# A change to a kernel

A Trainium2 kernel in raw Bass. Each change is traced through the code before it is run; then its result is given, and at the end why.

## The inputs

From the reference program:

~~~python
kernel_name = 'mk_sandwich_d1_jaxref_r8_2fe901'
~~~

The reference program's inputs, by name, type and shape:

~~~text
L0_attn_x: float32 [1, 2048, 128]
L0_attn_Wq: float32 [128, 128]
L0_attn_Wk: float32 [128, 128]
L0_attn_Wv: float32 [128, 128]
L0_attn_gq: float32 [8]
L0_attn_gk: float32 [8]
L0_attn_Wo: float32 [128, 128]
L0_attn_bo: float32 [128]
L0_attn_ln_w: float32 [128]
L0_attn_ln_b: float32 [128]
L0_ffn_ln_gamma: float32 [128]
L0_ffn_ln_beta: float32 [128]
L0_ffn_router_w: float32 [128, 8]
L0_ffn_gate_up_w: float32 [8, 128, 1024]
L0_ffn_down_w: float32 [8, 512, 128]
L0_ffn_shared_gate_up_w: float32 [128, 256]
L0_ffn_shared_down_w: float32 [128, 128]
~~~

## The kernel

This version passes the check below. Parts that the changes do not touch are left out, as marked.

~~~python
from contextlib import ExitStack
import concourse.bass as bass
from concourse import mybir
P = 128
T = 2048
D = 128
H = 16
HD = D // H
SLOTS = 4
G = 4
NG = H // G
TB = 512
SUB = TB // P
NB = T // TB
ST = T // P
E = 8
F = 512
FC = F // P
NQKV = 3 * D + H
NT = 15
NU = NT + 1
WE = 2 * F + FC * D
GS, DS = 3, 5
ROUNDS = NG * ST
LAG = 3
THRESH, SHARP, EPS, NORM_EPS = 0.29514, 15.0, 1e-5, 1e-12
QK_SCALE = 64.0
RSQRT_MAGIC = 1597463007.0
F32 = mybir.dt.float32
F32R = mybir.dt.float32r
F16 = mybir.dt.float16
BF16 = mybir.dt.bfloat16
I32 = mybir.dt.int32
# ... lines 34 to 42 left out
NCONST, NVEC = C_TILE + NT, 5 + HD + 3 * D
K_IDENT, K_UNDER, K_ONES = 0, P, 2 * P
# ... lines 45 to 54 stand in the diff
PROLOGUE = [("tokens", 0), ("project", 0), ("square", 0), ("tokens", 1), ("project", 1), ("high", 0),
            ("square", 1), ("turn", 0), ("tokens", 2), ("rounds", 1), ("high", 1), ("project", 2),
# ... lines 57 to 63 left out
PARTS = [(u, part) for u in range(1, NU) for part in (0, 1, 2)] + [(u, 1) for u in range(NU, NU + LAG)]
CARRIED_PARTS = PARTS[LAST_PART + 1 - FIRST_PART:]
def parts_in(i, k):
    parts = [(i - 1, *CARRIED_PARTS[n])
             for n, at in enumerate(CARRIED) if at == k and i > 1]
    parts += [(i, 0, part) for part, at in SHARED_PARTS.items() if at == k]
    if FIRST_PART <= k <= LAST_PART:
        parts.append((i, *PARTS[k - FIRST_PART]))
    return parts if i > 0 else []
def build(nc, x, wqkv, vecs, consts, ident16, wo, router, gu, down, out):
    ctx = ExitStack()
    with ctx:
        def sb(name, shape, dt=F32):
            return ctx.enter_context(nc.sbuf_tensor(name, shape, dt))
        def sem(name):
            return ctx.enter_context(nc.semaphore(name))
# ... lines 80 to 86 left out
        vg = sb("vg", [P, ST, H, HD])
# ... lines 88 to 101 left out
        gu_ring = sb("gu_ring", [P, GS, 4 * F], F16)
        dn_ring = sb("dn_ring", [P, DS, 2 * FC * D], F16)
# ... lines 104 to 124 left out
        pause = sb("pause", [P, 1])
# ... lines 126 to 134 left out
        place = sb("place", [P, SUB, E])
# ... lines 136 to 149 left out
        y_out = work[:, 14 * TB:14 * TB + NT * D].rearrange("p (n d) -> p n d", d=D)
        xg = work[:, 18 * TB:18 * TB + NT * D].bitcast(F16).rearrange("p (n d) -> p n d", d=2 * D)
        def gu_in(e):
            return work[:, e * WE:e * WE + (2 * F if e < E else 2 * P)]
        def down_in(e):
            return work[:, e * WE + 2 * F:(e + 1) * WE] if e < E else work[:, e * WE + 2 * P:e * WE + 3 * P]
# ... lines 156 to 161 stand in the diff
                return pro_ctx.enter_context(nc.sbuf_tensor(name, shape, dt))
            x_sb = scratch("x_sb", [P, ST, D])
# ... lines 164 to 181 left out
        gu_dram = nc.dram_tensor("gu_dram", (E, P, 4 * F), F16).ap()
        dn_dram = nc.dram_tensor("dn_dram", (E, P, 2 * FC * D), F16).ap()
# ... lines 184 to 187 left out
        AV = ctx.enter_context(nc.psum_tensor("AV", [P, TB], F32))
        GB = ctx.enter_context(nc.psum_tensor("GB", [P, TB], F32))
        UO = ctx.enter_context(nc.psum_tensor("UO", [P, 2, TB], F32))
        UB, OB = UO[:, 0, :], UO[:, 1, :]
# ... lines 192 to 210 left out
        weights_saved = [sem(f"weights_saved{n}") for n in range(GS)]
        mask_ready = sem("mask_ready")
        rank_mm = sem("rank_mm")
        slot_ready = sem("slot_ready")
# ... lines 215 to 217 left out
        tiles_in = [sem(f"tiles_in{n}") for n in range(3)]
        tile_mm = sem("tile_mm")
# ... lines 220 to 225 stand in the diff
        setup = sem("setup")
        pro = sem("pro")
# ... lines 228 to 245 left out
        av_mm = sem("av_mm")
        gateb_mm = sem("gateb_mm")
# ... lines 248 to 253 stand in the diff
        router_mm = sem("router_mm")
        diff_ready = sem("diff_ready")
        twt_ready = sem("twt_ready")
        gate_mm = sem("gate_mm")
        up_mm = sem("up_mm")
        gate_clipped = sem("gate_clipped")
        prod_ready = sem("prod_ready")
        sg_ready = sem("sg_ready")
        hid_ready = sem("hid_ready")
        hid_high = sem("hid_high")
        hid_split = sem("hid_split")
        down_mm = sem("down_mm")
        out_ready = sem("out_ready")
        out_saved = sem("out_saved")
        def late(i):
            return i == NB
        def gate_bank(i, u):
            return S[:, 0, :] if late(i) and u % 2 else GB[:]
        def up_bank(i, u):
            return (S[:, 1, :] if u % 2 else UB) if late(i) else GB[:]
# ... lines 274 to 282 stand in the diff
            return min(u + 2, NT)
        def tile_group(t):
# ... lines 285 to 287 left out
        def score_banks(i, k, half):
            pair = score_pair(2 * (i * ROUNDS + k) + half)
            return UO[:] if pair == 2 else S[:, 2 * pair:2 * pair + 2, :]
# ... lines 291 to 306 stand in the diff
            def count(self, ins):
                self.n += 1
# ... lines 309 to 316 left out
        def wait(eng, s, value):
            if not isinstance(value, int) or value > 0:
                eng.wait_ge(s, value)
        block = ctx.enter_context(nc.Block())
        @block.sync
        def _(sp):
# ... lines 323 to 327 left out
            for e in range(E + 1):
                sp.dma_start(gu_in(e), gu[:, e * 2 * F:e * 2 * F + (2 * F if e < E else 2 * P)]).then_inc(in_weights[e // 3], 16)
                sp.dma_start(down_in(e), down[:, e * FC * D:(e + 1) * FC * D if e < E else e * FC * D + D]).then_inc(in_weights[e // 3], 16)
            sp.wait_ge(cleared, 1)
            sp.dma_start(xs_dram.rearrange("(n p) d -> p n d", p=P),
                         gu_ring[:].rearrange("p n d -> p (n d)")[:, 0:NT * 2 * D].rearrange("p (n d) -> p n d", d=2 * D)).then_inc(xs_cleared, 16)
# ... lines 334 to 336 left out
            def stage(i, g):
                sp.wait_ge(gateb_mm, i * NG + g + 1)
                sp.wait_ge(score_mm, 2 * (i * ROUNDS + (g + 1) * ST))
                sp.dma_start(qT[:, g, :], q_dram[i + 1, :, g, :]).then_inc(q_staged[g], 16)
            def residual(i):
                wait(sp, out_ready, i - 2)
                sp.dma_start(x1[i % 2], x[:, (i - 1) * SUB:i * SUB, :]).then_inc(in_x1, 16)
            def save_weights(e):
                sp.wait_ge(weights_split, e + 1)
# ... lines 346 to 361 stand in the diff
                    sp.wait_ge(scattered, i * 2 * SUB * 16)
                    wait(sp, tile_mm, (i - 1) * NT)
                sp.dma_start(xg[:, t0:t1, :], xs_dram[t0 * P:t1 * P, :].rearrange("(n p) d -> p n d", p=P)).then_inc(tiles_in[n], 16)
            def save_y(i, t):
                if t == 0:
                    wait(sp, y_gathered[i % 2], (i - 1) // 2 * 2 * SUB * 16)
                sp.wait_ge(y_ready, (i - 1) * NU + t + 2)
                sp.dma_start(ys_dram[i % 2][t * P:(t + 1) * P, :], y_out[:, t, :]).then_inc(y_saved, 16)
            def save_result(i):
                sp.wait_ge(out_ready, i)
                sp.dma_start(out[:, (i - 1) * SUB:i * SUB, :], result).then_inc(out_saved, 16)
# ... lines 373 to 378 stand in the diff
                        save_y(i - 1, NT - 5 + t)
                if i > 1:
                    save_y(i - 1, NT - 2)
                load_tiles(i, 0)
                if i > 1:
                    save_y(i - 1, NT - 1)
                load_tiles(i, 1)
                load_tiles(i, 2)
                for t in range(3, NT):
# ... lines 388 to 411 left out
            for n in range(GS):
                sp.wait_ge(weights_saved[n], len(range(n, E, GS)) * 32)
            for i in range(1, NB + 1):
# ... lines 415 to 422 stand in the diff
            for g in range(NG):
                sp.wait_ge(q_staged[g], (NB - 1) * 16)
        @block.gpsimd
        def _(pool):
            nc.gpsimd.memset(gu_ring[:].rearrange("p n d -> p (n d)")[:, 0:NT * 2 * D], 0.0).then_inc(cleared, 1)
            for b in range(NB):
                for done, src, dst in ((hi_ready, (0, 0), HIGH_AGAIN), (lo_ready, LOW_SLOT, LOW_AGAIN)):
                    for w in (0, 1):
                        pool.wait_ge(done, b * 2 + w + 1)
                        nc.gpsimd.tensor_scalar(split[:, w, :, dst[w], :], split[:, w, :, src[w], :], 1.0, 0.0,
                                                ALU.mult, ALU.add).then_inc(repeated, 1)
            def scatter(i, pairs):
                if pairs[0] == 0:
                    pool.wait_ge(slot_ready, i)
                    pool.wait_ge(row_ready, i * 2)
                    if i == 1:
                        pool.wait_ge(xs_cleared, 16)
                    for n in range(3):
                        wait(pool, tiles_in[n], (i - 1) * 16)
                for n in pairs:
                    nc.gpsimd.indirect_dma_start(
                        xs_dram, bass.IndirectOffsetOnAxis(ap=slot[:, i % 2, n:n + 1], axis=0),
                        xrow[:, n % SUB, :], None).then_inc(scattered, 16)
            def gather(i, pairs):
                if pairs[0] == 0:
                    pool.wait_ge(y_saved, i * NT * 16)
                    if i == 1:
                        pool.wait_ge(q_saved, NB * 16)
                    if not late(i):
                        wait(pool, out_ready, i - 1)
                for n in pairs:
                    nc.gpsimd.indirect_dma_start(
                        (y_last if late(i) else y_tok)[:, n // SUB, n % SUB, :], None, ys_dram[i % 2],
                        bass.IndirectOffsetOnAxis(ap=slot[:, i % 2, n:n + 1], axis=0)).then_inc(y_gathered[i % 2], 16)
            def product(i, u):
                n = (i - 1) * NU + u
                pool.wait_ge(prod_ready, n + 1)
# ... lines 460 to 463 left out
            for i in range(1, NB + 1):
                if i == 1:
                    scatter(i, range(8))
                elif late(i):
                    scatter(i, range(8))
                    product(i - 1, NU - 2)
                    product(i - 1, NU - 1)
# ... lines 471 to 479 stand in the diff
                        gather(i - 1, (u - 1,))
                    elif 1 < i < NB and 1 <= u <= SUB:
# ... lines 482 to 484 left out
        def _(act):
# ... lines 486 to 489 left out
            def transposed(b):
                act.wait_ge(hT_mm, b + 1)
                wait(act, qkv_mm, b * SUB)
                nc.scalar.activation(hT, UB, ACT.Copy).then_inc(hT_ready, 1)
            def project(b):
                if b >= 2:
                    act.wait_ge(lo_ready, 2 * b - 2)
                for j in range(SUB):
                    act.wait_ge(qkv_mm, b * SUB + j + 1)
                    nc.scalar.activation(raw[b % 2][:, j, :], (GB, OB)[j % 2][:, 0:NQKV], ACT.Copy).then_inc(raw_ready, 1)
# ... lines 500 to 519 left out
            def tile_copied(i, t):
                act.wait_ge(tile_mm, (i - 1) * NT + t + 1)
                act.wait_ge(up_mm, (i - 1) * NU + t - 1 if t >= 3 else (i - 2) * NU + t + NT - 1)
                nc.scalar.activation(xT[:, t % 3, :], tile_bank(i, t), ACT.Copy).then_inc(tile_turned, 1)
            def hidden_high(i, c):
                n = (i - 1) * NU + c
                act.wait_ge(hid_ready, n + 1)
                if n >= LAG:
                    act.wait_ge(down_mm, n - LAG + 1)
                nc.scalar.activation(hid_hi[:, n % LAG], hid[c % 2], ACT.Copy).then_inc(hid_high, 1)
# ... lines 530 to 533 left out
            def sigmoids(i, k):
                for half in (0, 1):
                    act.wait_ge(score_mm, i * 2 * ROUNDS + 2 * k + half + 1)
# ... lines 537 to 563 left out
            for u, part in CARRIED_PARTS:
                if part == 0:
                    silu(NB - 1, u)
# ... lines 567 to 572 stand in the diff
                    hidden_high(NB, u - 1)
        @block.tensor
        def _(pe):
            pe.wait_ge(in_qkv, 16)
            pe.wait_ge(in_const, 3 * 16)
            def turn_hidden(b, turned):
                pe.wait_ge(h_ready, b * SUB + SUB)
                wait(pe, qk_copied, 4 * turned)
                wait(pe, hT_ready, b)
# ... lines 582 to 584 left out
            def project_qkv(b, turned):
# ... lines 586 to 588 left out
                wait(pe, qk_copied, 4 * turned)
                for j in range(SUB):
                    wait(pe, raw_ready, max(b * SUB + j - 1, 0))
                    bank, h, n = (GB, OB)[j % 2], hT[:, j * P:(j + 1) * P], 2 * D + H
                    nc.tensor.matmul(bank[:, 0:n], lnb_all[:], w_qkv[:, 0:n], start=True, stop=False)
                    nc.tensor.matmul(bank[:, 0:n], h, w_scaled[:], start=False, stop=True)
                    nc.tensor.matmul(bank[:, n:NQKV], h, w_qkv[:, n:NQKV], start=True, stop=True).then_inc(qkv_mm, 1)
            def turn_qk(b, projected, tokens):
# ... lines 597 to 599 left out
                for n in range(4):
# ... lines 601 to 604 left out
                    bank = (UB, OB)[n % 2][:].bitcast(F16)
                    for gg in (0, 1):
                        for j in range(SUB):
                            first = j * H + (2 * (n % 2) + gg) * G
# ... lines 609 to 612 left out
            def scores(i, k):
# ... lines 614 to 618 left out
                for j in range(G):
                    if j % 2 == 0:
                        wait(pe, sig_done, scores_before(2 * (i * ROUNDS + k) + j // 2))
# ... lines 622 to 628 left out
            def values(i, k):
                g, s = k // ST, k % ST
                if s == 0:
                    wait(pe, coll_ready, i * NG + g)
                if i == 0:
                    pe.wait_ge(vg_ready, s // SUB + 1)
                for j in range(G):
                    if j % 2 == 0:
                        pe.wait_ge(sig_done, i * 2 * ROUNDS + 2 * k + j // 2 + 1)
                    mm = nc.tensor.matmul(AV[32 * j:32 * j + HD, :], vg[:, s, G * g + j, :], res[:, k % 2, j, :],
                                          start=s == 0, stop=s == ST - 1)
                mm.then_inc(av_mm, 1)
            def gate_rows(i, g, readers):
# ... lines 642 to 645 left out
                nc.tensor.matmul(GB[:], gm_b[:], qT[:, g, :], start=False, stop=True).then_inc(gateb_mm, 1)
# ... lines 647 to 671 left out
            def free(readers):
                for s, value in readers:
                    wait(pe, s, value)
# ... lines 675 to 684 left out
            def turn_tile(i, t):
                pe.wait_ge(tiles_in[tile_group(t)], i * 16)
                if t >= 2 and late(i):
                    pe.wait_ge(tile_turned, (i - 1) * NT + t - 1)
                for w in (0, 1):
                    mm = nc.tensor.transpose(tile_bank(i, t)[:, w * P:(w + 1) * P], xg[:, t, w * P:(w + 1) * P], id16[:, K_IDENT:K_IDENT + P])
                mm.then_inc(tile_mm, 1)
            def three_passes(bank, w_hi, w_lo, v_hi, v_lo, first=True, last=True):
# ... lines 693 to 703 stand in the diff
                    mm = three_passes(bank[:, f], g[:, 0, w, f], g[:, 1, w, f], v[:, 0:P], v[:, P:2 * P])
                return mm
            def gate(i, u, readers):
                n, m = (i - 1) * NU + u, (i - 1) * NT + u - 1
                free(readers)
                if u == 0:
                    pe.wait_ge(xn_ready, i * 3)
# ... lines 711 to 723 stand in the diff
                free(readers)
                pe.wait_ge(hid_split, n + 1)
                for j in range(SUB):
                    t = slice(j * P, (j + 1) * P)
                    mm = three_passes(shared_bank(i)[:, j * D:(j + 1) * D], hid_hi[:, n % LAG, t], hid_lo[:, n % LAG, t],
                                      dn_shared[:, 0:D], dn_shared[:, D:2 * D])
                mm.then_inc(down_mm, 1)
                return [(y_ready, n + 1)]
            def hidden_out(i, u, readers):
# ... lines 733 to 740 stand in the diff
                                      c == 0, c == FC - 1)
                mm.then_inc(down_mm, 1)
                return [(y_ready, n + 1)]
            def turn_tiles(i, u, readers):
                free(readers)
                for t in turned_with(u):
                    turn_tile(i, t)
                return [(tile_turned, (i - 1) * NT + turned_until(u))]
            def unit_part(i, u, part, readers):
                if part == 0:
                    return gate(i, u, readers)
                if part == 2:
                    return up(i, u, readers)
                read = []
                if u > LAG:
                    read += hidden_out(i, u - LAG, readers)
                if turned_with(u):
                    read += turn_tiles(i, u, [] if u > LAG else readers)
                return read
            def rounds(i, experts, first=0):
                readers = [(gateb_copied, i * NG)] if experts else [(qk_copied, 4 * NB)]
                for k in range(first, ROUNDS):
                    parts = parts_in(i, k)
                    scores(i, k)
# ... lines 765 to 778 stand in the diff
                        project_first(i, k - PROJECT_ROUND, readers)
                    if k > 0:
                        values(i, k - 1)
                    elif i > 0:
                        values(i - 1, ROUNDS - 1)
                    if (i, LAG, 1) in parts:
                        readers = shared_out(i, readers)
                    for j, u, part in parts[1:]:
                        readers = unit_part(j, u, part, readers)
                    if k in GATE_ROUNDS:
                        g = GATE_ROUNDS.index(k)
                        gate_rows(i, g, readers)
                        readers = [(gateb_copied, i * NG + g + 1)]
            def late_out(i, u):
                n = (i - 1) * NU + u
# ... lines 794 to 800 stand in the diff
                    turn_hidden(b, turned)
                    tokens += 1
                elif what == "project":
                    project_qkv(b, turned)
                    projected += 1
                elif what == "turn":
                    turn_qk(b, projected, tokens)
                    turned += 1
                elif what == "rounds":
# ... lines 810 to 814 left out
            rounds(0, False, done)
            for i in range(1, NB):
# ... lines 817 to 838 stand in the diff
        def _(dve):
            v = nc.vector
            v.memset(sig_bias[:], -SHARP * THRESH).then_inc(setup, 1)
            v.memset(AV[:], 0.0).then_inc(setup, 1)
            v.memset(pause[:], 0.0).then_inc(out_saved, 16)
            s_var, s_t, s_fac = (small[:, n, :] for n in range(3))
            def stats(link, src, first=0, count=SUB):
# ... lines 846 to 863 left out
            def norms(j0, j1):
# ... lines 865 to 868 left out
                if j0 == 0:
                    dve.wait_ge(in_const, 3 * 16)
                    v.tensor_copy(lnb_all[:], col(V_LNB).to_broadcast([P, P])).then_inc(setup, 1)
                link(v.tensor_tensor(fac2[:, j0:j1], fac12[:, 1, j0:j1], var12[:, 1, j0:j1], ALU.mult))
                link(v.tensor_tensor(fac2[:, j0:j1], fac2[:, j0:j1], fac12[:, 0, j0:j1], ALU.mult))
            def tokens(b):
                wait(dve, hT_mm, b)
# ... lines 876 to 884 left out
            def gate_weights():
# ... lines 886 to 893 left out
                v.scalar_tensor_tensor(out=gm_a[:], in0=const_sb[:, C_MB:C_MB + P], scalar=gq_parts[:, 3:4], in1=gm_t[:],
                                       op0=ALU.mult, op1=ALU.add).then_inc(setup, 1)
                v.tensor_scalar(gm_b[:], const_sb[:, C_MA:C_MA + P], gq_parts[:, 4:5], None, ALU.mult).then_inc(setup, 1)
            def unit(b):
# ... lines 898 to 906 left out
                v.tensor_tensor(heads[b % 2], heads[b % 2], rn_t[:].rearrange("p (s n) -> p s n", s=SUB).unsqueeze(3)
                                .to_broadcast([P, SUB, 2 * H, HD]), ALU.mult).then_inc(unit_ready, 1)
# ... lines 909 to 936 left out
            def collapse(i, g):
                dve.wait_ge(av_mm, i * ROUNDS + (g + 1) * ST)
                dve.wait_ge(gateb_copied, i * NG + g + 1)
                if g == 0:
                    wait(dve, proj_mm, i)
                v.tensor_tensor(coll[:, g, :], AV[:], gate_q[:], ALU.mult).then_inc(coll_ready, 1)
            def attention_out(i, link):
                dve.wait_ge(proj_mm, i)
                sums = []
                for j in range(SUB + 1):
                    if j < SUB:
                        link.count(v.tensor_tensor(tok[:, j, :], GB[:, j * D:(j + 1) * D], vec_sb[:, V_BO:V_BO + D], ALU.add))
                        sums.append(link.n)
                    if j > 0:
# ... lines 951 to 957 stand in the diff
                for j in range(SUB):
                    ins = v.tensor_scalar(tok[:, j, :], tok[:, j, :], mv[:, j, 0:1], s_fac[:, j:j + 1], ALU.subtract, ALU.mult)
# ... lines 960 to 962 left out
                        link(ins)
# ... lines 964 to 969 stand in the diff
                    ins = v.tensor_scalar(tok[:, j, :], x1[i % 2][:, j, :], mv[:, j, 0:1], s_fac[:, j:j + 1], ALU.subtract, ALU.mult)
# ... lines 971 to 974 left out
            def expert_in(i):
                dve.wait_ge(n2_mm, i)
                v.tensor_scalar(xnT, GB[:], scale(S_GAM), scale(S_BET), ALU.mult, ALU.add).then_inc(xn_ready, 1)
            def shared_in(i):
                dve.wait_ge(xn_ready, i * 3 - 2)
                v.tensor_copy(xn_hi[:], xnT).then_inc(xn_ready, 1)
                dve.wait_ge(xn_ready, i * 3 - 1)
                v.tensor_tensor(xn_lo[:], xnT, xn_hi[:], ALU.subtract).then_inc(xn_ready, 1)
# ... lines 983 to 986 left out
            def rows_split(i):
                wait(dve, scattered, (i - 1) * 2 * SUB * 16)
# ... lines 989 to 991 left out
            def choose(i, link):
# ... lines 993 to 1008 left out
                for n in (0, 1):
                    link(v.tensor_tensor(hot[:, n], iota.unsqueeze(1).to_broadcast([P, SUB, E]),
                                         topf[:, :, n:n + 1].to_broadcast([P, SUB, E]), ALU.is_equal))
                v.tensor_tensor(mask[:], hot[:, 0], hot[:, 1], ALU.add).then_inc(mask_ready, 1)
            def places(i, link):
# ... lines 1014 to 1016 left out
                link(v.tensor_tensor(full[:], GB[:, SUB * E:(SUB + 1) * E].unsqueeze(2).to_broadcast([P, E, SUB]),
                                     k4.unsqueeze(1).to_broadcast([P, E, SUB]), ALU.is_gt))
                link(v.tensor_reduce(tiles[:], full[:], AX_X, ALU.add))
# ... lines 1020 to 1027 stand in the diff
                link(v.tensor_tensor(over[:], const_sb[:, C_TILE:C_TILE + NT].unsqueeze(2).to_broadcast([P, NT, E]),
                                     ends[:].unsqueeze(1).to_broadcast([P, NT, E]), ALU.is_ge))
                link(v.tensor_reduce(tilef[:], over[:], AX_X, ALU.add))
                v.tensor_scalar(tile_e[:, i % 2, :], tilef[:], float(E - 1), None, ALU.min).then_inc(tile_ready, 1)
            def hidden(i, u, part):
                n = (i - 1) * NU + u
                if part == 0:
                    dve.wait_ge(gate_mm, n + 1)
                    if n >= 2:
                        dve.wait_ge(sg_ready, n - 1)
                    v.tensor_scalar(gate_c[u % 2], gate_bank(i, u), scale(S_HI), scale(S_LO), ALU.min, ALU.max).then_inc(gate_clipped, 1)
                else:
                    dve.wait_ge(up_mm, n + 1)
                    dve.wait_ge(gate_clipped, n + 1)
                    if n >= 2:
                        dve.wait_ge(hid_ready, n - 1)
                    v.scalar_tensor_tensor(out=prod[u % 2], in0=gate_c[u % 2], scalar=scale(S_PROD), in1=up_bank(i, u),
# ... lines 1045 to 1051 stand in the diff
                    v.tensor_copy(hid_hi[:, n % LAG], hid[u % 2]).then_inc(hid_high, 1)
                dve.wait_ge(hid_high, n + 1)
                v.tensor_tensor(hid_lo[:, n % LAG], hid[u % 2], hid_hi[:, n % LAG], ALU.subtract).then_inc(hid_split, 1)
            def tile_copied(i, t):
                dve.wait_ge(tile_mm, (i - 1) * NT + max(t + 1, 2))
                if t >= 3 or i > 1:
                    dve.wait_ge(up_mm, (i - 1) * NU + t - 1 if t >= 3 else (i - 2) * NU + t + NT - 1)
                v.tensor_copy(xT[:, t % 3, :], tile_bank(i, t)).then_inc(tile_turned, 1)
            def outputs(i, u):
                dve.wait_ge(down_mm, (i - 1) * NU + u + 1)
                if u == 0:
                    v.tensor_scalar(acc[i % 2], shared_bank(i).rearrange("p (s d) -> p s d", s=SUB), scale(S_OUT), None, ALU.mult).then_inc(y_ready, 1)
                    return
                if u == 1:
                    wait(dve, y_saved, (i - 1) * NT * 16)
                v.tensor_scalar(y_out[:, u - 1, :], y_bank(i, u), scale(S_OUT), None, ALU.mult).then_inc(y_ready, 1)
            def drain(i, n):
                if n < 2:
                    hidden_low(i, NU - 2 + n)
                outputs(i, NU - LAG + n)
            def unit_part(i, u, part):
                if part == 0:
                    hidden(i, u, 0)
                elif part == 1:
                    if not late(i):
                        for t in turned_with(u):
# ... lines 1078 to 1086 stand in the diff
            def weight_max(e):
                if e % 3 == 0:
# ... lines 1089 to 1091 left out
            def bound_all():
                link.after(link.n)
                link.count(v.tensor_reduce(bound[:, 1:3], wmax[:], AX_X, ALU.max))
                link(v.tensor_reduce(bound[:, 0:1], vec_sb[:, V_GAM:V_BET + 1], AX_X, ALU.add, apply_absolute_value=True))
# ... lines 1096 to 1119 left out
            def split_weights(e):
                if e < E:
# ... lines 1122 to 1124 left out
                    if e >= GS:
                        dve.wait_ge(weights_saved[e % GS], e // GS * 32)
# ... lines 1127 to 1142 left out
            def finish(i, link, step):
                y = y_last if late(i) else y_tok
                if step in (0, 1):
                    dve.wait_ge(y_gathered[i % 2], (i + 1) // 2 * 2 * SUB * 16)
                    for j in range(SUB):
                        link.count(v.scalar_tensor_tensor(out=acc[i % 2][:, j, :], in0=y[:, step, j, :], scalar=twt[:, i % 2, step, j:j + 1],
                                                          in1=acc[i % 2][:, j, :], op0=ALU.mult, op1=ALU.add))
                    link.after(link.n)
                if step == 2:
# ... lines 1152 to 1164 stand in the diff
                dve.wait_ge(gateb_mm, i * NG + g + 1)
                wait(dve, coll_ready, i * NG + g)
                v.tensor_scalar(gate_q[:], GB[:], 1.0 / QK_SCALE, None, ALU.mult).then_inc(gateb_copied, 1)
            def rounds(i, experts):
                for k in range(ROUNDS):
                    if experts:
# ... lines 1171 to 1175 left out
                            choose(i, link)
                            rows_scaled(i, link)
# ... lines 1178 to 1186 stand in the diff
                        if k == BOUND_ROUND:
                            bound_all()
# ... lines 1189 to 1193 left out
                        collapse(i, k // ST - 1)
                    elif k == 0 and i > 0:
# ... lines 1196 to 1203 stand in the diff
            collapse(NB - 1, NG - 1)
            attention_out(NB, link)
            expert_in(NB)
            choose(NB, link)
# ... lines 1208 to 1223 stand in the diff
    a = {k[3:]: np.asarray(v) for k, v in inputs.items()}
    f = np.float32
    rows = np.arange(P)
    same_head = rows[:, None] // 32 == rows[None, :] // 32
    first = (rows[:, None] % 32) < 16
    consts = np.concatenate([np.eye(P), same_head & first, same_head & ~first,
# ... lines 1230 to 1266 left out
~~~

## The check

Each version is built for the chip and then run in the instruction-level simulator with its race detector on. The run must end, and the outputs must be finite and agree with the reference within bounds. A version can fail by a data race, a semaphore race, a deadlock, NaN or inf, wrong values, a read of memory that it has not written, or a refusal by the build. The simulator fills memory that was never written with NaN and refuses most reads of bytes that still belong to an earlier tile.

## Change 1, to the kernel above

~~~diff
--- before.py
+++ after.py
@@ -45,10 +45,11 @@
 S_X, S_W, S_D, S_HI, S_LO, S_SIG, S_PROD, S_OUT, S_GAM, S_BET, S_RX = range(11)
 X_TOP, HID_BITS = 14, 22
 OUT_ROUND, TURN_ROUND, ROUTE_ROUND, RANK_ROUND = 1, 8, 9, 11
-FINISH_ROUND = 36
-FIRST_PART, LAST_PART = 22, 60
-CARRIED = (10, 12, 13, 14, 15, 16, 17, 18, 19)
-SHARED_PARTS = {0: 17, 2: 20, 1: 21}
+FINISH_ROUNDS = (37, 38, 40, 41, 43, 44, 46)
+FIRST_PART, LAST_PART = 23, 60
+CARRIED = (5, 12, 13, 14, 15, 16, 17, 18, 19, 20)
+SPLIT_SHARED_ROUND = 13
+SHARED_PARTS = {0: 21, 1: 21, 2: 22}
 PROJECT_ROUND = LAST_PART + 1
 GATE_ROUNDS = (ST - 1, 2 * ST - 1, 3 * ST - 1, LAST_PART)
 MAX_ROUND, BOUND_ROUND, SCALE_ROUND, SPLIT_ROUND = 17, 26, 29, 33
@@ -156,6 +157,9 @@
         kT = sb("kT", [P, NG, T], F16)
         res = sb("res", [P, 2, G, TB])
         y_last = res[:, 0, 0:2, :].rearrange("p n (s d) -> p n s d", d=D)
+        kT_rows, res_rows, vg_rows = kT[:].rearrange("p g t -> p (g t)"), res[:].rearrange("p n g t -> p (n g t)").bitcast(F16), vg[:].rearrange("p s h d -> p (s h d)").bitcast(F16)
+        gu_more = [kT_rows[:, n * 4 * F:(n + 1) * 4 * F] for n in range(4)] + [res_rows[:, n * 4 * F:(n + 1) * 4 * F] for n in (2, 3)]
+        dn_more = [vg_rows[:, n * 2 * FC * D:(n + 1) * 2 * FC * D] for n in range(4)]
         NQK = 2 * SUB * H
         with ExitStack() as pro_ctx:
             def scratch(name, shape, dt=F32):
@@ -220,6 +224,8 @@
         tile_turned = sem("tile_turned")
         gu_loaded = [sem(f"gu_loaded{n}") for n in range(GS)]
         dn_loaded = [sem(f"dn_loaded{n}") for n in range(DS)]
+        gu_extra = [sem(f"gu_extra{n}") for n in range(len(gu_more))]
+        dn_extra = [sem(f"dn_extra{n}") for n in range(len(dn_more))]
         y_ready = sem("y_ready")
         y_saved = sem("y_saved")
         y_gathered = [sem(f"y_gathered{n}") for n in (0, 1)]
@@ -248,6 +254,8 @@
         gateb_copied = sem("gateb_copied")
         coll_ready = sem("coll_ready")
         proj_mm = sem("proj_mm")
+        proj_read = sem("proj_read")
+        place_ready = sem("place_ready")
         n2_ready = sem("n2_ready")
         n2_mm = sem("n2_mm")
         xn_ready = sem("xn_ready")
@@ -274,9 +282,29 @@
         def shared_bank(i):
             return UB if late(i) else GB[:]
         def y_bank(i, u):
-            return ((OB if u % 2 else AV[:]) if late(i) else GB[:])[:, 0:D]
+            return ((OB if u % 2 else AV[:]) if late(i) or (i == NB - 1 and u >= NU - LAG) else GB[:])[:, 0:D]
         def tile_bank(i, t):
             return S[:, 2 + t % 2, :].bitcast(F16)[:, 0:2 * P] if late(i) else GB[:].bitcast(F16)[:, (2 + t % 2) * 2 * P:(3 + t % 2) * 2 * P]
+        def high_by_act(i, u):
+            return late(i) or i == NB - 1 and u >= NU - 2
+        def place_of(i, t, ring, loaded, more, extra, first):
+            if late(i) and first <= t < first + len(more):
+                return more[t - first], extra[t - first], 16
+            m = (i - 1) * NT + (t - len(more) if late(i) and t >= first else t)
+            return ring[:, m % len(loaded), :], loaded[m % len(loaded)], (m // len(loaded) + 1) * 16
+        def reader_of(i, t, depth, more, first):
+            if late(i) and first <= t < first + len(more):
+                return 0
+            v = (t - len(more) if late(i) and t >= first else t) - depth
+            if v < 0:
+                i, v = i - 1, v + NT
+            elif late(i) and v >= first:
+                v += len(more)
+            return (i - 1) * NU + v + 2 if i > 0 else 0
+        def gu_place(i, t):
+            return place_of(i, t, gu_ring, gu_loaded, gu_more, gu_extra, 1)
+        def dn_place(i, t):
+            return place_of(i, t, dn_ring, dn_loaded, dn_more, dn_extra, 0)
         def turned_with(u):
             return (0, 1) if u == 0 else tuple(range(u + 1, min(u + 2, NT)))
         def turned_until(u):
@@ -291,16 +319,18 @@
         def turned_bank(b, n):
             dst = (q_out if b else qT[:]) if n < 2 else kT[:, :, b * TB:(b + 1) * TB]
             return dst[:, 2 * (n % 2):2 * (n % 2) + 2, :], (UB, OB)[n % 2].bitcast(F16).rearrange("p (g t) -> p g t", g=2)
-        def rsqrt(link, v, y, t):
-            link(nc.vector.tensor_scalar(t.bitcast(I32), v.bitcast(I32), 1, None, ALU.logical_shift_right))
-            link(nc.vector.tensor_scalar(y.bitcast(I32), t.bitcast(I32), -1.0, RSQRT_MAGIC, ALU.mult, ALU.add))
-            link(nc.vector.tensor_tensor(t, y, y, ALU.mult))
-            link(nc.vector.tensor_tensor(t, t, v, ALU.mult))
-            link(nc.vector.scalar_tensor_tensor(out=t, in0=t, scalar=-10.0 / 3, in1=t, op0=ALU.add, op1=ALU.mult))
-            link(nc.vector.scalar_tensor_tensor(out=y, in0=t, scalar=5.0, in1=y, op0=ALU.add, op1=ALU.mult))
-            link(nc.vector.scalar_tensor_tensor(out=t, in0=y, scalar=-0.5 * 0.375 ** 3, in1=y, op0=ALU.mult, op1=ALU.mult))
-            link(nc.vector.tensor_tensor(t, t, v, ALU.mult))
-            link(nc.vector.scalar_tensor_tensor(out=y, in0=t, scalar=1.5 * 0.375, in1=y, op0=ALU.add, op1=ALU.mult))
+        def rsqrt(link, v, y, t, halves=(0, 1)):
+            if 0 in halves:
+                link(nc.vector.tensor_scalar(t.bitcast(I32), v.bitcast(I32), 1, None, ALU.logical_shift_right))
+                link(nc.vector.tensor_scalar(y.bitcast(I32), t.bitcast(I32), -1.0, RSQRT_MAGIC, ALU.mult, ALU.add))
+                link(nc.vector.tensor_tensor(t, y, y, ALU.mult))
+                link(nc.vector.tensor_tensor(t, t, v, ALU.mult))
+                link(nc.vector.scalar_tensor_tensor(out=t, in0=t, scalar=-10.0 / 3, in1=t, op0=ALU.add, op1=ALU.mult))
+            if 1 in halves:
+                link(nc.vector.scalar_tensor_tensor(out=y, in0=t, scalar=5.0, in1=y, op0=ALU.add, op1=ALU.mult))
+                link(nc.vector.scalar_tensor_tensor(out=t, in0=y, scalar=-0.5 * 0.375 ** 3, in1=y, op0=ALU.mult, op1=ALU.mult))
+                link(nc.vector.tensor_tensor(t, t, v, ALU.mult))
+                link(nc.vector.scalar_tensor_tensor(out=y, in0=t, scalar=1.5 * 0.375, in1=y, op0=ALU.add, op1=ALU.mult))
         class Steps:
             def __init__(self, eng, s, base):
                 self.eng, self.s, self.base, self.n = eng, s, base, 0
@@ -346,16 +376,15 @@
                 sp.dma_start(gu_dram[e], gu_ring[:, e % GS, :]).then_inc(weights_saved[e % GS], 16)
                 sp.dma_start(dn_dram[e], dn_ring[:, e % GS, :]).then_inc(weights_saved[e % GS], 16)
             def load_weights(i, t):
-                m = (i - 1) * NT + t
                 e = sp.value_load(tile_e[0:1, i % 2, t:t + 1], min_val=0, max_val=E - 1)
-                if m >= GS:
-                    n = m - GS
-                    sp.wait_ge(up_mm, n // NT * NU + n % NT + 2)
-                sp.dma_start(gu_ring[:, m % GS, :], gu_dram[bass.ds(e, 1)].rearrange("o p n -> p (o n)")).then_inc(gu_loaded[m % GS], 16)
-                if m >= DS:
-                    n = m - DS
-                    sp.wait_ge(down_mm, n // NT * NU + n % NT + 2)
-                sp.dma_start(dn_ring[:, m % DS, :], dn_dram[bass.ds(e, 1)].rearrange("o p n -> p (o n)")).then_inc(dn_loaded[m % DS], 16)
+                if late(i) and t == 0:
+                    sp.wait_ge(av_mm, NB * ROUNDS)
+                wait(sp, up_mm, reader_of(i, t, GS, gu_more, 1))
+                to, loaded, _ = gu_place(i, t)
+                sp.dma_start(to, gu_dram[bass.ds(e, 1)].rearrange("o p n -> p (o n)")).then_inc(loaded, 16)
+                wait(sp, down_mm, reader_of(i, t, DS, dn_more, 0))
+                to, loaded, _ = dn_place(i, t)
+                sp.dma_start(to, dn_dram[bass.ds(e, 1)].rearrange("o p n -> p (o n)")).then_inc(loaded, 16)
             def load_tiles(i, n):
                 t0, t1 = ((0, 2), (2, 8), (8, NT))[n]
                 if n == 0:
@@ -373,6 +402,20 @@
             def experts(i, attention):
                 staged = 0
                 sp.wait_ge(tile_ready, i)
+                if late(i):
+                    for t in range(5):
+                        load_weights(i, t)
+                    for n in range(3):
+                        load_tiles(i, n)
+                    for t in range(5):
+                        save_y(i - 1, NT - 5 + t)
+                        load_weights(i, 5 + t)
+                    for t in range(10, NT):
+                        load_weights(i, t)
+                        save_y(i, t - 10)
+                    for t in range(5, NT):
+                        save_y(i, t)
+                    return
                 for t in range(3):
                     load_weights(i, t)
                     if i > 1:
@@ -415,8 +458,6 @@
                 experts(i, i < NB - 1)
                 if i < NB:
                     residual(i + 1)
-            for t in range(NT - 5, NT):
-                save_y(NB, t)
             save_result(NB - 1)
             save_result(NB)
             sp.wait_ge(out_saved, 16 * (NB + 1))
@@ -471,9 +512,8 @@
                 else:
                     scatter(i, (0, 1, 2, 3))
                     product(i - 1, NU - 2)
-                    scatter(i, (4, 5))
+                    scatter(i, (4, 5, 6, 7))
                     product(i - 1, NU - 1)
-                    scatter(i, (6, 7))
                 for u in range(NU if late(i) else NU - 2):
                     product(i, u)
                     if late(i) and 1 <= u <= 2 * SUB:
@@ -567,6 +607,9 @@
             for u in range(NU + 1):
                 if u < NU:
                     silu(NB, u)
+                if u == 0:
+                    hidden_high(NB - 1, NU - 2)
+                    hidden_high(NB - 1, NU - 1)
                 for t in turned_with(u):
                     tile_copied(NB, t)
                 if u > 0:
@@ -693,11 +736,11 @@
                 for n, (w, v) in enumerate(((w_hi, v_hi), (w_hi, v_lo), (w_lo, v_hi))):
                     mm = nc.tensor.matmul(bank, w, v, start=first and n == 0, stop=last and n == 2)
                 return mm
-            def expand(bank, u, m, w):
+            def expand(bank, u, i, w):
                 if u == 0:
                     g = gu_shared[:].rearrange("p (h w n) -> p h w n", h=2, w=2)
                     return three_passes(bank, g[:, 0, w, :], g[:, 1, w, :], xn_hi[:], xn_lo[:])
-                g = gu_ring[:, m % GS, :].rearrange("p (h w n) -> p h w n", h=2, w=2)
+                g = gu_place(i, u - 1)[0].rearrange("p (h w n) -> p h w n", h=2, w=2)
                 v = xT[:, (u - 1) % 3, :]
                 for c in range(FC):
                     f = slice(c * P, (c + 1) * P)
@@ -711,13 +754,13 @@
                     pe.wait_ge(weights_split, E + 1)
                 else:
                     pe.wait_ge(tile_turned, m + 1)
-                    pe.wait_ge(gu_loaded[m % GS], (m // GS + 1) * 16)
-                expand(gate_bank(i, u), u, m, 0).then_inc(gate_mm, 1)
+                    pe.wait_ge(*gu_place(i, u - 1)[1:])
+                expand(gate_bank(i, u), u, i, 0).then_inc(gate_mm, 1)
                 return [(gate_clipped, n + 1)]
             def up(i, u, readers):
                 n, m = (i - 1) * NU + u, (i - 1) * NT + u - 1
                 free(readers)
-                expand(up_bank(i, u), u, m, 1).then_inc(up_mm, 1)
+                expand(up_bank(i, u), u, i, 1).then_inc(up_mm, 1)
                 return [(prod_ready, n + 1)]
             def shared_out(i, readers):
                 n = (i - 1) * NU
@@ -733,8 +776,8 @@
                 n, m = (i - 1) * NU + u, (i - 1) * NT + u - 1
                 free(readers)
                 pe.wait_ge(hid_split, n + 1)
-                pe.wait_ge(dn_loaded[m % DS], (m // DS + 1) * 16)
-                w = dn_ring[:, m % DS, :].rearrange("p (h c d) -> p h c d", h=2, c=FC)
+                pe.wait_ge(*dn_place(i, u - 1)[1:])
+                w = dn_place(i, u - 1)[0].rearrange("p (h c d) -> p h c d", h=2, c=FC)
                 for c in range(FC):
                     t = slice(c * P, (c + 1) * P)
                     mm = three_passes(y_bank(i, u), hid_hi[:, n % LAG, t], hid_lo[:, n % LAG, t], w[:, 0, c, :], w[:, 1, c, :],
@@ -765,14 +808,16 @@
                     if experts:
                         if k == OUT_ROUND:
                             project_last(i)
+                            readers = [(proj_read, i)]
                         if k == TURN_ROUND:
+                            free(readers)
                             turn_tokens(i)
                         if k == ROUTE_ROUND:
                             route(i)
                             readers = [(diff_ready, i)]
                         if k == RANK_ROUND:
                             rank(i, readers)
-                            readers = [(slot_ready, i)]
+                            readers = [(place_ready, i)]
                     for j, u, part in parts[:1]:
                         readers = unit_part(j, u, part, readers)
                     if PROJECT_ROUND <= k < PROJECT_ROUND + NG - 1:
@@ -794,7 +839,7 @@
                 if u == 0:
                     shared_out(i, [(prod_ready, n + LAG)])
                 else:
-                    hidden_out(i, u, [(y_ready, n - 1)] if u >= 3 else [])
+                    hidden_out(i, u, [(y_ready, n - 1)])
             done, tokens, projected, turned = 0, 0, 0, 0
             for what, b in PROLOGUE:
                 if what == "tokens":
@@ -817,22 +862,26 @@
                 rounds(i, True)
             values(NB - 1, ROUNDS - 1)
             project_last(NB)
+            readers = unit_part(NB - 1, *CARRIED_PARTS[0], [(proj_read, NB)])
+            free(readers)
             turn_tokens(NB)
             route(NB)
             rank(NB, [(diff_ready, NB)])
-            readers = [(slot_ready, NB)]
-            for u, part in CARRIED_PARTS:
+            readers = [(place_ready, NB)]
+            for u, part in CARRIED_PARTS[1:-LAG]:
                 readers = unit_part(NB - 1, u, part, readers)
             for u in range(NU):
                 n = (NB - 1) * NU + u
                 gate(NB, u, readers if u == 0 else [(gate_clipped, n - 1)] if u >= 2 else [])
-                if u >= LAG:
+                if u == 0:
+                    up(NB, u, [])
+                if u < LAG:
+                    late_out(NB - 1, NU - LAG + u)
+                else:
                     late_out(NB, u - LAG)
+                turn_tiles(NB, u, [])
                 if u > 0:
-                    turn_tiles(NB, u, [])
-                up(NB, u, ([(prod_ready, n - 1)] if u > 0 else []) + ([(y_ready, (NB - 1) * NU + 1)] if u == LAG + 1 else []))
-                if u == 0:
-                    turn_tiles(NB, u, [])
+                    up(NB, u, [(prod_ready, n - 1)] + ([(y_ready, (NB - 1) * NU + 1)] if u == LAG + 1 else []))
             for u in range(NU - LAG, NU):
                 late_out(NB, u)
         @block.vector
@@ -951,7 +1000,7 @@
                         link.after(sums[j - 1])
                         link.count(v.bn_stats(bst[:, j - 1, :], tok[:, j - 1, :]))
                 link.after(link.n)
-                dve.memset(pause[:], 0.0)
+                dve.memset(pause[:], 0.0).then_inc(proj_read, 1)
                 aggregate(link)
                 variance(link, s_var, 0, SUB, False)
                 rsqrt(link, s_var, s_fac, s_t)
@@ -964,6 +1013,8 @@
                 dve.wait_ge(in_x1, i * 16)
                 link(v.tensor_tensor(x1[i % 2], tok[:], x1[i % 2], ALU.add))
                 stats(link, lambda j: x1[i % 2][:, j, :])
+                if i > 1:
+                    unit_part(i - 1, *CARRIED_PARTS[0])
                 variance(link, s_var, 0, SUB, True)
                 rsqrt(link, s_var, s_fac, s_t)
                 for j in range(SUB):
@@ -1020,8 +1071,9 @@
                 link(v.tensor_tensor(upto[:], tiles[:].unsqueeze(1).to_broadcast([P, E, E]), under, ALU.mult))
                 link(v.tensor_reduce(ends[:], upto[:], AX_X, ALU.add))
                 link(v.tensor_tensor(starts[:], ends[:], tiles[:], ALU.subtract))
-                link(v.scalar_tensor_tensor(out=place[:], in0=starts[:].unsqueeze(1).to_broadcast([P, SUB, E]), scalar=float(P),
-                                            in1=GB[:, 0:SUB * E].rearrange("p (s e) -> p s e", s=SUB), op0=ALU.mult, op1=ALU.add))
+                v.scalar_tensor_tensor(out=place[:], in0=starts[:].unsqueeze(1).to_broadcast([P, SUB, E]), scalar=float(P),
+                                       in1=GB[:, 0:SUB * E].rearrange("p (s e) -> p s e", s=SUB), op0=ALU.mult, op1=ALU.add).then_inc(place_ready, 1)
+                dve.wait_ge(place_ready, i)
                 link(v.tensor_tensor(picked[:], hot[:], place[:].unsqueeze(1).to_broadcast([P, 2, SUB, E]), ALU.mult))
                 link(v.tensor_reduce(slotf[:], picked[:].rearrange("p n s e -> p (n s) e"), AX_X, ALU.add))
                 v.tensor_copy(slot[:, i % 2, :], slotf[:]).then_inc(slot_ready, 1)
@@ -1045,7 +1097,7 @@
                                            op0=ALU.mult, op1=ALU.mult).then_inc(prod_ready, 1)
             def hidden_low(i, u):
                 n = (i - 1) * NU + u
-                if not late(i):
+                if not high_by_act(i, u):
                     dve.wait_ge(hid_ready, n + 1)
                     if n >= LAG:
                         dve.wait_ge(down_mm, n - LAG + 1)
@@ -1078,9 +1130,15 @@
                             tile_copied(i, t)
                         if u > LAG:
                             outputs(i, u - LAG)
-                    if 2 <= u < NU + 2:
+                    if late(i) and u < LAG:
+                        outputs(i - 1, NU - LAG + u)
+                    elif late(i):
+                        outputs(i, u - LAG)
+                    if late(i) and u < 2:
+                        hidden_low(i - 1, NU - 2 + u)
+                    elif 2 <= u < NU + 2:
                         hidden_low(i, u - 2)
-                    if u == LAG or u > LAG and late(i):
+                    if u == LAG and not late(i):
                         outputs(i, u - LAG)
                 else:
                     hidden(i, u, 2)
@@ -1152,13 +1210,15 @@
                     stats(link, lambda j: acc[i % 2][:, j, :])
                 if step == 3:
                     variance(link, s_var, 0, SUB, False)
-                    rsqrt(link, s_var, s_fac, s_t)
+                    rsqrt(link, s_var, s_fac, s_t, (0,))
                 if step == 4:
+                    rsqrt(link, s_var, s_fac, s_t, (1,))
+                if step == 5:
                     for j in range(SUB):
                         link.count(v.tensor_scalar(acc[i % 2][:, j, :], acc[i % 2][:, j, :], mv[:, j, 0:1], s_fac[:, j:j + 1],
                                                    ALU.subtract, ALU.mult))
                     link.after(link.n)
-                if step == 5:
+                if step == 6:
                     dve.wait_ge(out_saved, i * 16)
                     v.tensor_tensor(result, acc[i % 2], x1[i % 2], ALU.add).then_inc(out_ready, 1)
             def gates(i, g):
@@ -1178,9 +1238,11 @@
                         if k == RANK_ROUND:
                             rows_split(i)
                             places(i, link)
+                        for j, u, part in parts_in(i, k):
+                            if k != CARRIED[0]:
+                                unit_part(j, u, part)
+                        if k == SPLIT_SHARED_ROUND:
                             shared_in(i)
-                        for j, u, part in parts_in(i, k):
-                            unit_part(j, u, part)
                     else:
                         if MAX_ROUND <= k < MAX_ROUND + E + 1:
                             weight_max(k - MAX_ROUND)
@@ -1196,8 +1258,8 @@
                         collapse(i - 1, NG - 1)
                     if k in GATE_ROUNDS:
                         gates(i, GATE_ROUNDS.index(k))
-                    if i > 1 and FINISH_ROUND <= k < FINISH_ROUND + 6:
-                        finish(i - 1, link, k - FINISH_ROUND)
+                    if i > 1 and k in FINISH_ROUNDS:
+                        finish(i - 1, link, FINISH_ROUNDS.index(k))
             rounds(0, False)
             for i in range(1, NB):
                 rounds(i, True)
@@ -1208,16 +1270,17 @@
             rows_scaled(NB, link)
             rows_split(NB)
             places(NB, link)
-            shared_in(NB)
-            for u, part in CARRIED_PARTS:
+            for u, part in CARRIED_PARTS[1:-LAG]:
                 unit_part(NB - 1, u, part)
+                if u == NU - 2 and part == 0:
+                    shared_in(NB)
             for u in range(NU):
                 for part in (0, 2, 1) if u == 0 else (0, 1, 2):
                     unit_part(NB, u, part)
             for n in range(LAG):
                 drain(NB, n)
             for i in (NB - 1, NB):
-                for step in range(6):
+                for step in range(7):
                     finish(i, link, step)
 def _layout(inputs):
     import numpy as np
~~~

### Trace

1. Hunks in order.
- Constants: seven `FINISH_ROUNDS`, `FIRST_PART` 23, ten `CARRIED`, `SPLIT_SHARED_ROUND`, and the shared parts at rounds 21, 21, 22.
- `gu_more` (views of `kT`, `res`) and `dn_more` (views of `vg`).
- Semaphores `gu_extra`, `dn_extra`, `proj_read`, `place_ready`.
- `y_bank` gives OB/AV to block 3, u>=13. New helpers: `high_by_act`, `place_of`, `reader_of`.
- `rsqrt` in halves.
- SP: `load_weights` goes through the helpers, plus a late path in `experts`; the trailing `save_y` loop is removed.
- Pool: scatter 4..7 in one piece.
- ACT: two `hidden_high` of block 3 in the tail.
- PE: `expand`, waits, readers, tail order.
- DVE: `proj_read`, an up part inside `attention_out`, `place_ready`, late outputs, `finish` steps, `shared_in` moved.

2. Do the views fit? `kT` holds 4*2048 = 8192 F16 per partition, four rows of 4F = 2048. `res` holds 4096 fp32 = 8192 F16, and rows 2 and 3 are exactly `res[:, 1]`. `y_last` is `res[:, 0, 0:2]` = 1024 fp32 = row 0, so it is disjoint. `vg` holds 2048 fp32 = 4096 F16, four rows of 2*FC*D = 1024. No new space is taken.

3. Are the old contents of the three buffers finished with? The printed PE readers are `scores` and `values`; the first late load does `sp.wait_ge(av_mm, NB * ROUNDS)` = 256, the final `values(NB-1, 63)`. The Trainium skill's TensorE page says matmuls complete in program order, so the earlier `kT` reads are done too. ACT's writes of `res` precede `sig_done`, which `values` waited for. Any other alias of these buffers would stand in left-out lines.

4. Part lists. `PARTS` has 45+3 = 48 entries; rounds 23..60 take 38, ending with (13,1) at 60. `CARRIED_PARTS` is (13,2),(14,0),(14,1),(14,2),(15,0),(15,1),(15,2),(16,1),(17,1),(18,1): ten, matching `CARRIED`. The slice `[1:-LAG]` leaves the six parts of u=14 and 15.

5. Slot arithmetic, gu, block 4.
- t=0 gives m=45, slot 0, value 256; the reader is v=-3 -> block 3 v=12 -> up_mm 46, which is u=13, the user of m=42.
- t=1..6 are extras.
- t=7 gives m=46 and up_mm 47 (m=43, u=14).
- t=11 gives m=50, v=2 -> 8, up_mm 58 (m=47 was t=8, u=9).
- t=12 gives v=3 -> 9, up_mm 59 (m=48 was t=9, u=10).

dn: t=4 gives m=45, down_mm 44. t=8 waits 48. t=9 gives v=0 -> 4, down_mm 54 (t=4, u=5). All agree with the slot's last user. For block 2, t=0, the results 14 (gu) and 12 (dn) equal the old formula. PE waits on the same tuple through `*gu_place(i, u - 1)[1:]`.

6. GB in ordinary rounds. Projection is accumulated from round 61 to round 1, and no part lies between. Round 5 runs up(13) after `readers = [(proj_read, i)]`; DVE increments that on `memset(pause)` after `link.after(link.n)`, behind every GB read in `attention_out`. `turn_tokens` at 8 now frees `prod_ready`. Could DVE wait for up(13) before PE can reach it? DVE has already posted `proj_read` before that `unit_part`, and rounds 2..4 need only scores and values. At i=1 no carried part exists, and `if i > 1` matches. DVE skips round `CARRIED[0]`, so the part is not run twice.

7. `place_ready` replaces `slot_ready` for GB after rank. The printed GB reads are `full` (linked earlier) and `place` itself, which carries the increment. The consumer `picked` is behind `dve.wait_ge(place_ready, i)`, so the same-engine read after write has its semaphore.

8. Round 21: PE runs gate(i,0), then turn_tiles with `gate_clipped` as reader, then up in round 22 behind `tile_turned`. DVE takes clip, two tile copies, then the product. `tile_copied(2, 1)` waits up_mm 15, met at round 14. Pool's scatter 4..7 waits only on product 14, from (14,2) at round 14. SP's last carried save depends on (18,1) at round 20. No cycle.

9. Tail, u=0. PE: gate (GB, after prod_ready 48), up (UB), then late_out(3,13) into OB with y_ready 44, hid_split 46 (set at (15,1)). DVE order 0, 2, 1: clip, product (hid_ready 47 from Pool product(3,14)), outputs(3,13) at down_mm 46, hidden_low(3,14) at hid_high 47. ACT: silu, then high(3,14) needing down_mm 44, high(3,15) needing 45; both were met by (14,1) and (15,1).

10. Can ACT's hid_high increment overtake DVE's for n=45? The clip that feeds silu(4,0) is issued by DVE after hidden_low(3,13), which itself waited for hid_high 46. Whether silu waits for that clip is in left-out lines, though it must read `gate_c`. The two incrementing engines are then ordered.

11. u=1, 2, 3. late_out(3,14) uses AV, whose collapse was read before project_last; late_out(3,15) returns to OB with y_ready 46, so output 13 is read. late_out(4,0) writes UB after prod_ready 51. late_out(4,1) on OB waits y_ready 48, late_out(4,2) on AV waits 49. The old `if u >= 3` exemption has gone.

12. SP's late queue against PE. Saves of block 3 need y_ready 44..48; load 8 needs down_mm 48, at PE u=2. Pool blocks in gather(3,0) after product(4,1) until y_saved 720, yet DVE reaches outputs(3,15) with only product(4,0) and earlier. outputs(4,1) waits the same 720 at u=4, also reachable. Load 9 issues gu, then waits down_mm 54, PE u=8, where gate(8) needs gu t=7, already issued. Load 10 waits 55, PE u=9; load 12 waits up_mm 59 and down_mm 57, both at or before u=10, while gate(10) needs t=9. Every wait is met by earlier work.

13. Saves: `save_y(i, t - 10)` for 10..14 gives 0..4, then 5..14: fifteen in all, so the removed loop is covered. The early `return` skips left-out lines of `experts`; what they hold for i=4 cannot be seen, but `save_result(NB-1)` and `save_result(NB)` remain outside.

14. DVE finish: seven rounds and `range(7)` agree; rsqrt's halves split between steps 3 and 4, with `s_*` untouched by the printed work between rounds 41 and 44. `shared_in` moves later but stays before gate(i,0), which waits xn_ready 3i. Aliases of `xnT` are in left-out lines. Drain and late outputs cover u 0..15 once each.

15. Weighing: no fault followed from the printed lines. The riskiest new access is the DMA of expert weights over `kT`, `res` and `vg`, closed by `sp.wait_ge(av_mm, NB * ROUNDS)`; next is the reuse of OB/AV, closed by `[(y_ready, n - 1)]`. The remaining risk lies in unseen aliases and skipped lines. The forecast is a pass.

Verdict before the run: it passes the check (chance of passing: 82 in 100).

### Result

The version passed the check. It also gave the right result on a Trainium2 chip.

## Why change 1 passed

A near version failed with a semaphore race:

~~~text
SemaphoreRace: DVE (I-12120) waits for semaphore $195 hid_high >= 48, which can be met by DVE (I-12118) (incremented it to 48) and also by Activation (I-3359) (incremented it to 49): on hardware the wait may pass after either.
~~~

From that version to this one:

~~~diff
--- before.py
+++ after.py
@@ -286,4 +286,6 @@
         def tile_bank(i, t):
             return S[:, 2 + t % 2, :].bitcast(F16)[:, 0:2 * P] if late(i) else GB[:].bitcast(F16)[:, (2 + t % 2) * 2 * P:(3 + t % 2) * 2 * P]
+        def high_by_act(i, u):
+            return late(i) or i == NB - 1 and u >= NU - 2
         def place_of(i, t, ring, loaded, more, extra, first):
             if late(i) and first <= t < first + len(more):
@@ -606,4 +608,7 @@
                 if u < NU:
                     silu(NB, u)
+                if u == 0:
+                    hidden_high(NB - 1, NU - 2)
+                    hidden_high(NB - 1, NU - 1)
                 for t in turned_with(u):
                     tile_copied(NB, t)
@@ -1093,5 +1098,5 @@
             def hidden_low(i, u):
                 n = (i - 1) * NU + u
-                if not late(i):
+                if not high_by_act(i, u):
                     dve.wait_ge(hid_ready, n + 1)
                     if n >= LAG:
~~~

The easiest place to break is the moment `hid_high` passes from DVE to ACT. In block 3, `n = (i - 1) * NU + u` gives 46 and 47 for u = 14 and 15, and block 4 starts at 48.

In the near version `hidden_low` still tested `if not late(i)`. DVE therefore made the `hid_hi` copy for n = 47 itself, raising the count to 48 (I-12118), and then waited for 48 (I-12120). ACT's `hidden_high(NB, 0)` adds the increment to 49 (I-3359), and its printed waits are only `hid_ready` 49 and `down_mm` 46. Nothing placed that increment after DVE's wait or after DVE's increment to 48, so either engine's increment could satisfy it. The rule that such a wait is refused comes from the message.

Here `high_by_act` is true for block 3 from `u >= NU - 2`. ACT runs `hidden_high(NB - 1, NU - 2)` and `hidden_high(NB - 1, NU - 1)` ahead of `hidden_high(NB, 0)`, so 47, 48 and 49 come from one engine; the Trainium skill's PSUM page calls the ScalarE queue strict FIFO. DVE's last increment, 46, is consumed in `hidden_low(3, 13)` before DVE issues the block 4 clip. Likely `silu(NB, 0)` waits for that clip before ACT's first increment; its body is left out.

The trace in hindsight. Step 10 decided it: it asked about the handover at n = 45 and found the clip order, resting on the left-out body of silu.

Step 12 is false in "both at or before u=10". down_mm 57 belongs to n = 56, block 4 u = 8, and `late_out(NB, u - LAG)` issues it at PE u = 11. up_mm 59 is at u = 10. There is still no cycle, since gate(11) needs t = 10, already issued.

Step 8 is false in "waits only on product 14": on the Pool queue that scatter also stands behind `scatter(i, (0, 1, 2, 3))`, with its `slot_ready`, `row_ready` and `tiles_in` waits.

Steps 3, 13 and 14 left aliases or skipped lines open; the pass shows no fault there in the simulator, and the chip run gave the right result.

To carry over. When the increments of one counting semaphore pass from one engine to another, find the last wait on the old engine's increments and check that the new engine's first increment is ordered after it, or after the increments that it counted.
